# A change to a kernel

A Trainium2 kernel in raw Bass. Each change is traced through the code before it is run; then its result is given, and at the end why.

## The inputs

From the reference program:

~~~python
kernel_name = 'mk_seq_postln_d4_jaxref_r8_89b6f9'
~~~

The reference program's inputs, by name, type and shape:

~~~text
L0_attn_x: float32 [8, 512, 128]
L0_attn_W_disp: float32 [128, 256]
L0_attn_W_val: float32 [128, 128]
L0_attn_rel_pos_emb: float32 [64, 16]
L0_attn_W_strain: float32 [16, 16]
L0_attn_W_pos: float32 [16, 16]
L0_attn_W_bond: float32 [16, 1]
L0_attn_W_dmg: float32 [16, 16]
L0_attn_b_dmg: float32 [16]
L0_attn_W_dmg_out: float32 [16, 1]
L0_attn_b_dmg_out: float32 [1]
L0_attn_W_cproj: float32 [128, 128]
L0_ffn_Wr: float32 [128, 8]
L0_ffn_Wg: float32 [8, 128, 64]
L0_ffn_Wu: float32 [8, 128, 64]
L0_ffn_Wd: float32 [8, 64, 128]
L0_ffn_Sg: float32 [128, 128]
L0_ffn_Su: float32 [128, 128]
L0_ffn_Sd: float32 [128, 128]
L0_ffn_expert_bias: float32 [8]
L1_attn_w_qkv: float32 [128, 384]
L1_attn_w_out: float32 [128, 128]
L1_attn_b_out: float32 [128]
L1_ffn_gate_w: float32 [8, 128]
L1_ffn_experts_gate_up: float32 [8, 352, 128]
L1_ffn_experts_down: float32 [8, 128, 176]
L1_ffn_shared_gate_w: float32 [352, 128]
L1_ffn_shared_up_w: float32 [352, 128]
L1_ffn_shared_down_w: float32 [128, 352]
L1_ffn_shared_expert_gate_w: float32 [1, 128]
L2_attn_W_q: float32 [128, 128]
L2_attn_W_k: float32 [128, 128]
L2_attn_W_v: float32 [128, 128]
L2_ffn_gate_w: float32 [32, 128]
L2_ffn_w1: float32 [32, 128, 96]
L2_ffn_w3: float32 [32, 128, 96]
L2_ffn_w2: float32 [32, 96, 128]
L2_ffn_e_bias: float32 [32]
L3_attn_Wq: float32 [128, 128]
L3_attn_Wk: float32 [128, 128]
L3_attn_Wv: float32 [128, 128]
L3_attn_Wo: float32 [128, 128]
L3_attn_lambda_q1: float32 [4]
L3_attn_lambda_k1: float32 [4]
L3_attn_lambda_q2: float32 [4]
L3_attn_lambda_k2: float32 [4]
L3_attn_subln_g: float32 [8]
L3_ffn_wqkv: float32 [2, 128, 1536]
L3_ffn_q_scale: float32 [2, 64]
L3_ffn_k_scale: float32 [2, 64]
L3_ffn_wo: float32 [2, 512, 128]
L3_ffn_ln_g: float32 [2, 128]
L3_ffn_ln_b: float32 [2, 128]
L3_ffn_w1: float32 [2, 128, 682]
L3_ffn_b1: float32 [2, 682]
L3_ffn_w2: float32 [2, 341, 128]
L3_ffn_b2: float32 [2, 128]
~~~

## The kernel

This version passes the check below. Parts that the changes do not touch are left out, as marked.

~~~python
import math
from contextlib import ExitStack
import numpy as np
import concourse.bass as bass
from concourse import mybir
F32 = mybir.dt.float32
BF16 = mybir.dt.bfloat16
ALU = mybir.AluOpType
ACT = mybir.ActivationFunctionType
AX = mybir.AxisListType.X
P = 128
NB = 8
T = 512
TT = T // P
NTOK = NB * T // P
BIG = 1e30
LAMBDA_INIT = 0.8 - 0.6 * math.exp(-0.3 * 12)
STAGES = (0, 7)
class Signals:
    def __init__(self, sem, per):
        self.sem, self.per = sem, per
    def wait(self, eng, turn, n):
        eng.wait_ge(self.sem, turn * self.per + n)
class Stage:
    def __init__(self, nc, ctx):
        self.nc, self.ctx, self.sems = nc, ctx, []
        ctx.callback(self.clear)
    CLEARED = []
    def clear(self):
        for sem in Stage.CLEARED:
            self.nc.release_semaphore(sem)
        Stage.CLEARED = list(self.sems)
        for sem in self.sems:
            self.nc.gpsimd.sem_clear(sem)
    def sb(self, name, shape, dt=F32):
        return self.ctx.enter_context(self.nc.sbuf_tensor(name, shape, dt))
    def sem(self, name):
        self.sems.append(self.nc.alloc_semaphore(name))
        return self.sems[-1]
    def sig(self, name, per):
        return Signals(self.sem(name), per)
def layernorm(nc, tag, X, Y, PS, C):
    with ExitStack() as ctx:
# ... lines 44 to 53 left out
        spread = s.sem(f"{tag}_spread")
        block = ctx.enter_context(nc.Block())
        @block.tensor
        def _(pe):
# ... lines 58 to 66 left out
            for n in range(NTOK):
                mm = pe.matmul(PS[:, n // TT, bass.ts(n % TT, P)], rstd[:, n:n + 1].to_broadcast([P, P]),
                               C["ident"], start=True, stop=True)
                if n % TT == TT - 1:
                    mm.then_inc(spread, 1)
        @block.vector
        def _(dve):
            with dve.Fori(0, NB) as b:
                dve.wait_ge(mean_ready, b + 1)
                dve.tensor_tensor(Y[:, b, :], Y[:, b, :], PS[:, b, :], ALU.subtract).then_inc(centred, 1)
            dve.wait_ge(var_ready, 1)
            dve.tensor_scalar(std[:, :], PS[:, 0, 0:NTOK], 1e-5, None, ALU.add).then_inc(eps_added, 1)
            dve.wait_ge(std_ready, 1)
            dve.reciprocal(rstd[:, :], std[:, :]).then_inc(rstd_ready, 1)
            with dve.Fori(0, NB) as b:
                dve.wait_ge(spread, b + 1)
                dve.tensor_tensor(X[:, b, :], Y[:, b, :], PS[:, b, :], ALU.mult)
        @block.scalar
        def _(act):
            with act.Fori(0, NB) as b:
                act.wait_ge(centred, b + 1)
                act.activation(X[:, b, :], Y[:, b, :], ACT.Square).then_inc(squared, 1)
            act.wait_ge(eps_added, 1)
            act.activation(std[:, :], std[:, :], ACT.Sqrt).then_inc(std_ready, 1)
def moe(nc, tag, X, Y, PS, C, W, kind, E, K, NT):
    EW = E + (1 if kind in ("top_softmax", "softmax_top") else 0)
    NV = E + 8 - K
    NR = W["router"].shape[1]
    SENT, PICKED = -3e38, 3e38
    with ExitStack() as ctx:
# ... lines 97 to 125 left out
        LOG = PS[:, 0:2, :].rearrange("p a b -> p (a b)")[:, 0:NTOK * 32].rearrange("p (n e) -> p n e", e=32)
        @block.sync
        def _(sp):
            C["load"](sp, tag)
        @block.gpsimd
        def _(pool):
            pool.memset(parts[:, :, :], 0.0).then_inc(cleared, 1)
            pool.memset(vals[:, :, E:NV], SENT).then_inc(cleared, 1)
        @block.tensor
        def _(pe):
# ... lines 136 to 141 left out
            for b in range(NB):
                TP = PS[:, b, 0:T // 2].bitcast(BF16)
# ... lines 144 to 147 left out
            def down(b, f):
                hid_ready.wait(pe, b, f + 1)
                if f == 0:
                    out_kept.wait(pe, b, 0)
                pe.matmul(PS[:, 6, :], W["down"][:, bass.ts(f, P)], hid[:, f % 3, :],
                          start=(f == 0), stop=(f == NT - 1)).then_inc(hid_used.sem, 1)
# ... lines 154 to 170 left out
        def _(act):
            if kind == "top_softmax":
                act.wait_ge(exp_in, 1)
                act.activation(score[:, :, :], score[:, :, :], ACT.Exp).then_inc(exp_out, 1)
            elif kind == "softmax_top":
                act.wait_ge(exp_in, 1)
                act.activation(score[:, :, :], score[:, :, :], ACT.Exp).then_inc(exp_out, 1)
# ... lines 178 to 190 left out
        def _(dve):
            chain = [0]
            def then(ins):
                chain[0] += 1
                ins.then_inc(step, 1)
                dve.wait_ge(step, chain[0])
            def over(a, n):
                return a.rearrange("p (n o) -> p n o", o=1).to_broadcast([P, NTOK, n])
            C["weights"](dve, tag)
            dve.wait_ge(logits_ready, 1)
            if kind == "top_softmax":
                bias = W["bias"].rearrange("p (o e) -> p o e", o=1).to_broadcast([P, NTOK, E])
                dve.wait_ge(cleared, 2)
                then(dve.tensor_tensor(vals[:, :, 0:E], LOG[:, :, 0:E], bias, ALU.add))
                pick_from = vals
            elif kind == "softmax_top":
                then(dve.tensor_reduce(tot[:, :], LOG[:, :, 0:E], AX, ALU.max))
                then(dve.tensor_tensor(score[:, :, 0:E], LOG[:, :, 0:E], over(tot[:, :], E), ALU.subtract))
# ... lines 209 to 214 left out
            else:
                bias = W["bias"].rearrange("p (o e) -> p o e", o=1).to_broadcast([P, NTOK, E])
                dve.wait_ge(exp_out, 1)
                dve.wait_ge(cleared, 2)
                then(dve.tensor_tensor(vals[:, :, 0:E], score[:, :, 0:E], bias, ALU.add))
            for n in range(NTOK):
                m = dve.max(top[:, n, :], vals[:, n, 0:E])
# ... lines 222 to 227 left out
            if kind == "top_softmax":
# ... lines 229 to 231 left out
                source = score
            elif kind == "softmax_top":
                source = vals
            else:
# ... lines 236 to 241 left out
            if kind == "top_softmax":
                then(dve.memset(wt[:, :, E:EW], 1.0))
            elif kind == "softmax_top":
                then(dve.tensor_scalar(score[:, :, E:EW], score[:, :, E:EW], 1.0, None, ALU.add))
                then(dve.reciprocal(wt[:, :, E:EW], score[:, :, E:EW]))
# ... lines 247 to 272 left out
                dve.tensor_tensor(Y[:, b, :], X[:, b, :], PS[:, 6, :], ALU.add).then_inc(out_kept.sem, 1)
TERMS = [(0, 0), (0, 1), (1, 0), (0, 2), (2, 0), (1, 1)]
def attn(nc, tag, X, Y, PS, C, W, causal):
    D = 8 if causal else 4
    SW = 64 if causal else 32
    HG = P // SW
    NG = 8
    NO = NG * HG // 4
    MR = 6 * D
    NU = TT * HG
    NPR = HG // 2
    STEPS = NG * TT
    with ExitStack() as ctx:
        s = Stage(nc, ctx)
        xs = s.sb(f"{tag}_xs", [P, T])
        qk = s.sb(f"{tag}_qk", [P, 2, T])
        rot = s.sb(f"{tag}_rot", [P, 2, T])
        qk_parts = s.sb(f"{tag}_qk_parts", [P, 3, 2, T], BF16)
        q_str = s.sb(f"{tag}_q_str", [P, NG, T], BF16)
        k_str = s.sb(f"{tag}_k_str", [P, NG, T], BF16)
        q_max = s.sb(f"{tag}_q_max", [P, 2, T], BF16)
        v_aug = s.sb(f"{tag}_v_aug", [P, TT, 16, 32])
        mx = s.sb(f"{tag}_mx", [P, 2, TT, HG])
        mx_rest = s.sb(f"{tag}_mx_rest", [P, TT, HG])
        neg_max = s.sb(f"{tag}_neg_max", [P, 2, TT, P], BF16)
        probs = s.sb(f"{tag}_probs", [P, 3, HG, T])
        o_raw = s.sb(f"{tag}_o_raw", [P, NO, T])
        rsum = s.sb(f"{tag}_rsum", [P, 2, T])
        oc = s.sb(f"{tag}_oc", [P, 2, T])
        sq = s.sb(f"{tag}_sq", [P, T])
        lam = s.sb(f"{tag}_lam", [P, 8])
        set_up = s.sem(f"{tag}_set_up")
        lam_in = s.sem(f"{tag}_lam_in")
        lam_exp = s.sem(f"{tag}_lam_exp")
        lam_step = s.sem(f"{tag}_lam_step")
        xs_ready = s.sig(f"{tag}_xs_ready", 1)
        qk_ready = s.sig(f"{tag}_qk_ready", 1)
        v_ready = s.sig(f"{tag}_v_ready", 1)
        v_kept = s.sig(f"{tag}_v_kept", 1)
        split_step = s.sig(f"{tag}_split_step", 6 if not causal else 5)
        parts_ready = s.sig(f"{tag}_parts_ready", 1)
        spread = s.sig(f"{tag}_spread", 2 * NG)
        q_kept = s.sig(f"{tag}_q_kept", NG)
        k_kept = s.sig(f"{tag}_k_kept", NG)
        scored = s.sig(f"{tag}_scored", NG * NU)
        maxed = s.sig(f"{tag}_maxed", NG * NU)
        max_step = s.sig(f"{tag}_max_step", 3 * NG)
        neg_ready = s.sig(f"{tag}_neg_ready", NG)
        neg_turned = s.sig(f"{tag}_neg_turned", NG)
        q_max_ready = s.sig(f"{tag}_q_max_ready", NG)
        shifted = s.sig(f"{tag}_shifted", STEPS * NPR)
        exped = s.sig(f"{tag}_exped", STEPS * NPR)
        pv_done = s.sig(f"{tag}_pv_done", STEPS)
        o_kept = s.sig(f"{tag}_o_kept", NO)
        gathered = s.sig(f"{tag}_gathered", 1)
        post = s.sig(f"{tag}_post", 1 if causal else 7)
        squares = s.sig(f"{tag}_squares", 1)
        ms_ready = s.sig(f"{tag}_ms_ready", 1)
# ... lines 331 to 335 left out
        NEGT = PS[:, 7, 0:T // 2].bitcast(BF16)
        def o_tile(g):
            return (g // 2, (g % 2) * 2) if causal else (g, 0)
        def head_v(g, j):
            return 2 * g + j if causal else 4 * (g % 4) + j
        def keys(tt):
            return (tt + 1) * P if causal else T
        def first_query(st):
            return st * P if causal else 0
        def keep_o(act, b, g):
            o, slot = o_tile(g)
            if slot + HG == 4:
                pv_done.wait(act, b, (g + 1) * TT)
                act.activation(o_raw[:, o, :], PS[:, 6, :], ACT.Copy).then_inc(o_kept.sem, 1)
        @block.sync
        def _(sp):
            C["load"](sp, tag)
        @block.gpsimd
        def _(pool):
            pool.memset(neg_max[:, :, :, :], 0.0).then_inc(set_up, 1)
            pool.memset(v_aug[:, :, :, :], 0.0).then_inc(set_up, 1)
            pool.wait_ge(set_up, 2)
            pool.memset(v_aug[:, :, :, 8:9], 1.0).then_inc(set_up, 1)
        @block.tensor
        def _(pe):
            C["weights"](pe, tag)
            def pass1(b, g, tt):
                for j in range(HG):
                    u = g * NU + tt * HG + j
                    if u >= 2:
                        maxed.wait(pe, b, u - 1)
                    strip = slice(SW * j, SW * (j + 1))
                    n = keys(tt)
                    mm = pe.matmul(PS[:, u % 2, 0:n], q_str[strip, g, bass.ts(tt, P)], k_str[strip, g, 0:n],
                                   start=True, stop=not causal)
                    if causal:
                        mm = pe.matmul(PS[:, u % 2, tt * P:n], C["ident_bf"], W["mask"],
                                       start=False, stop=True)
                    mm.then_inc(scored.sem, 1)
            def pass2(b, g, st):
                if st == 0:
                    q_max_ready.wait(pe, b, g + 1)
                t0 = first_query(st)
                for pr in range(NPR):
                    v = (g * TT + st) * NPR + pr
                    if v >= 2:
                        exped.wait(pe, b, v - 1)
                    for j in (2 * pr, 2 * pr + 1):
                        bank = 2 + 2 * (v % 2) + j % 2
                        strip = slice(SW * j, SW * (j + 1))
                        mm = pe.matmul(PS[:, bank, 0:T - t0], k_str[strip, g, bass.ts(st, P)],
                                       q_max[strip, g % 2, t0:T], start=True, stop=not causal)
                        if causal:
                            mm = pe.matmul(PS[:, bank, 0:P], C["ident_bf"], W["mask_t"], start=False, stop=True)
                    mm.then_inc(shifted.sem, 1)
            def pv(b, g, st):
                o, slot = o_tile(g)
                exped.wait(pe, b, (g * TT + st + 1) * NPR)
                if st == 0 and slot == 0 and o > 0:
                    o_kept.wait(pe, b, o)
                t0 = first_query(st)
                for j in range(HG):
                    at = 32 * (slot + j)
                    mm = pe.matmul(PS[at:at + 32, 6, t0:T], v_aug[:, st, head_v(g, j), :],
                                   probs[:, (g * TT + st) % 3, j, 0:T - t0], start=(st == 0), stop=(st == TT - 1))
                mm.then_inc(pv_done.sem, 1)
            def turn_max(b, g):
                neg_ready.wait(pe, b, g + 1)
                if g >= 1:
                    q_max_ready.wait(pe, b, g)
                for tt in range(TT):
                    mm = pe.transpose(NEGT[:, bass.ts(tt, P)], neg_max[:, g % 2, tt, :], C["ident_bf"])
                mm.then_inc(neg_turned.sem, 1)
            with pe.Fori(0, NB) as b:
                done.wait(pe, b, 0)
                for n, name in enumerate(["q", "k"] if causal else ["q", "k", "q_sw", "k_sw"]):
                    mm = pe.matmul(PS[:, n, :], W[name], X[:, b, :], start=True, stop=True)
                mm.then_inc(qk_ready.sem, 1)
                xs_ready.wait(pe, b, 1)
                for st in range(TT):
                    mm = pe.matmul(PS[:, 7, bass.ts(st, P)], xs[:, bass.ts(st, P)], W["v"], start=True, stop=True)
                mm.then_inc(v_ready.sem, 1)
                parts_ready.wait(pe, b, 1)
                for g in range(NG):
                    for n, kept in enumerate((q_kept, k_kept)):
                        if g >= 2:
                            kept.wait(pe, b, g - 1)
                        for i in range(3):
                            at = ((n * 3 + i) * NG + g) * P
                            mm = pe.matmul(PS[:, 2 + 2 * n + g % 2, :], W["strips"][:, at:at + P],
                                           qk_parts[:, i, n, :], start=(i == 0), stop=(i == 2))
                        mm.then_inc(spread.sem, 1)
                q_kept.wait(pe, b, NG)
                k_kept.wait(pe, b, NG)
                v_kept.wait(pe, b, 1)
                for g in range(2):
                    for tt in range(TT):
                        pass1(b, g, tt)
                turn_max(b, 0)
                for g in range(NG):
                    for st in range(TT):
                        if g + 2 < NG:
                            pass1(b, g + 2, st)
                        pass2(b, g, st)
                        if (g, st) > (0, 0):
                            pv(b, *((g, st - 1) if st else (g - 1, TT - 1)))
                        if st == 1 and g + 1 < NG:
                            turn_max(b, g + 1)
                pv(b, NG - 1, TT - 1)
                o_kept.wait(pe, b, NO)
                maxed.wait(pe, b, NG * NU)
                for par in range(NO // 4):
                    for n, name in enumerate(("pick_o", "pick_sum")):
                        for i in range(4):
                            mm = pe.matmul(PS[32 * i:32 * i + 32, 2 * par + n, :], W[name],
                                           o_raw[:, 4 * par + i, :], start=True, stop=True)
                mm.then_inc(gathered.sem, 1)
                if not causal:
                    squares.wait(pe, b, 1)
                    pe.matmul(PS[:, 4, :], W["mean8"], sq[:, :], start=True, stop=True).then_inc(ms_ready.sem, 1)
                o_ready.wait(pe, b, 1)
                pe.matmul(PS[:, 5, :], W["out"], oc[:, 0, :], start=True, stop=True).then_inc(projected.sem, 1)
        @block.scalar
        def _(act):
            C["weights"](act, tag)
            if not causal:
                act.wait_ge(lam_in, 1)
                act.activation(lam[:, 2:4], lam[:, 0:2], ACT.Exp).then_inc(lam_exp, 1)
            with act.Fori(0, NB) as b:
                done.wait(act, b, 0)
                act.activation(xs[:, :], X[:, b, :], ACT.Copy).then_inc(xs_ready.sem, 1)
                for g in range(NG):
                    spread.wait(act, b, 2 * g + 2)
                    act.activation(k_str[:, g, :], PS[:, 4 + g % 2, :], ACT.Identity, bias=W["ones_rows"])\
                       .then_inc(k_kept.sem, 1)
                for g in range(NG):
                    for st in range(TT):
                        n = T - first_query(st)
                        step = g * TT + st
                        if step >= 3:
                            pv_done.wait(act, b, step - 2)
                        for pr in range(NPR):
                            v = step * NPR + pr
                            shifted.wait(act, b, v + 1)
                            bank = 2 + 2 * (v % 2)
                            act.activation(probs[:, step % 3, 2 * pr:2 * pr + 2, 0:n], PS[:, bank:bank + 2, 0:n],
                                           ACT.Exp).then_inc(exped.sem, 1)
                        if st == 0 and g > 0:
                            keep_o(act, b, g - 1)
                keep_o(act, b, NG - 1)
                if not causal:
                    post.wait(act, b, 5)
                    act.activation(sq[:, :], oc[:, 0, :], ACT.Square).then_inc(squares.sem, 1)
                    ms_ready.wait(act, b, 1)
                    act.activation(rsum[:, 0, :], PS[:, 4, :], ACT.Sqrt, bias=W["eps"]).then_inc(rms_ready.sem, 1)
        @block.vector
        def _(dve):
            C["weights"](dve, tag)
            if not causal:
                for n in range(2):
                    dve.tensor_tensor(sq[:, 4 * n:4 * n + 4], W["lam_q"][:, 4 * n:4 * n + 4],
# ... lines 497 to 506 left out
            def maxima(b, g, tt):
                for j in range(HG):
                    u = g * NU + tt * HG + j
                    scored.wait(dve, b, u + 1)
                    if tt == 0 and j == 0 and g >= 2:
                        max_step.wait(dve, b, 3 * (g - 1))
                    dve.tensor_reduce(mx[:, g % 2, tt, j:j + 1], PS[:, u % 2, 0:keys(tt)], AX, ALU.max)\
                       .then_inc(maxed.sem, 1)
            def negate(b, g):
                rows = neg_max[:, g % 2, :, :].rearrange("p t (j w) -> p t j w", w=SW)
                maxed.wait(dve, b, (g + 1) * NU)
                if g >= 2:
# ... lines 519 to 531 left out
            def add_max(b, g):
                neg_turned.wait(dve, b, g + 1)
                if g >= 2:
                    shifted.wait(dve, b, (g - 1) * TT * NPR)
                dve.tensor_tensor(q_max[:, g % 2, :], q_str[:, g, :], NEGT, ALU.add).then_inc(q_max_ready.sem, 1)
            with dve.Fori(0, NB) as b:
                qk_ready.wait(dve, b, 1)
                done.wait(dve, b, 0)
                if causal:
                    dve.tensor_scalar(qk[:, 0, :], PS[:, 0, :], float(D) ** -0.5, None, ALU.mult)\
                       .then_inc(split_step.sem, 1)
# ... lines 543 to 556 left out
                   .then_inc(split_step.sem, 1)
                split_step.wait(dve, b, n + 2)
                dve.tensor_copy(qk_parts[:, 1, :, :], qk[:, :, :]).then_inc(split_step.sem, 1)
                split_step.wait(dve, b, n + 3)
                dve.tensor_tensor(qk_parts[:, 2, :, :], qk[:, :, :], qk_parts[:, 1, :, :], ALU.subtract)\
                   .then_inc(parts_ready.sem, 1)
                v_ready.wait(dve, b, 1)
                dve.tensor_copy(v_aug[:, :, :, 0:8].rearrange("p s h e -> p (s h) e"),
                                PS[:, 7, :].rearrange("p (sh e) -> p sh e", e=8)).then_inc(v_kept.sem, 1)
                for g in range(NG):
                    spread.wait(dve, b, 2 * g + 1)
                    dve.tensor_copy(q_str[:, g, :], PS[:, 2 + g % 2, :]).then_inc(q_kept.sem, 1)
                for g in range(2):
                    for tt in range(TT):
                        maxima(b, g, tt)
                    negate(b, g)
                q_kept.wait(dve, b, NG)
                add_max(b, 0)
                for g in range(NG):
                    for st in range(TT):
                        if g + 2 < NG:
                            maxima(b, g + 2, st)
                        if st == 1 and g + 1 < NG:
                            add_max(b, g + 1)
                    if g + 2 < NG:
                        negate(b, g + 2)
                gathered.wait(dve, b, 1)
                if causal:
                    dve.reciprocal(rsum[:, 0, :], PS[:, 1, :]).then_inc(post.sem, 1)
                    post.wait(dve, b, 1)
# ... lines 587 to 609 left out
def attn0(nc, tag, X, Y, PS, C, W, scratch):
    W1 = 63
    NQ, NK, H = 4, 4, 8
    NCH = 2 * NQ * NK
    RING = 3
    GATE = ACT.Gelu
    with ExitStack() as ctx:
# ... lines 617 to 678 left out
        TILE = 16 * 2 * 64 * P
        def chunk(n):
            return n // 16, (n // 4) % 4, n % 4
        def batches(eng, body, tail):
            body(0, 0, None, 1)
            body(1, 1, 0, 2)
            with eng.Fori(1, NB // 2 - 1) as i:
                body(i * 2, 0, i * 2 - 1, i * 2 + 1)
                body(i * 2 + 1, 1, i * 2, i * 2 + 2)
            body(NB - 2, 0, NB - 3, NB - 1)
            body(NB - 1, 1, NB - 2, None)
            tail(NB - 1, 1)
        def plan(n):
            if n in (1, 3, 5, 7):
                return "soften", (n - 1) // 2
            if n == 9:
                return "exp", 0
            if n in (14, 17, 20, 23):
                return "combine", (n - 14) // 3
            if n == 26:
                return "finish", 0
            if n == 28:
                return "project", 0
            return None, 0
        def damage(eng, par, n):
            g, q, k = chunk(n)
            d0 = 16 * q + k
            row = d_pad[:, par, g, :]
            part = [row.ap[0][0], row.ap[0][1]]
            later = bass.AP(tensor=row.tensor, offset=row.offset + d0, ap=[part, [4, 4], [1, T]])
            own = bass.AP(tensor=row.tensor, offset=row.offset + W1, ap=[part, [0, 4], [1, T]])
            return eng.tensor_tensor(dmg[:, n % RING, :, :], later, own, ALU.subtract)
# ... lines 711 to 749 left out
            def body(b, par, before, after):
                d_kept.wait(pool, b, 1)
                for n in range(NCH):
                    g, q, k = chunk(n)
                    if k == 3:
                        continue
                    if n >= RING:
                        dmg_used.wait(pool, b, n - RING + 1)
                    else:
                        dmg_used.wait(pool, b, 0)
                    damage(pool, par, n).then_inc(dmg_in_pool.sem, 1)
# ... lines 761 to 787 left out
            def soften(b, par, tt):
                logit_ready.wait(pe, b, 8)
                if tt >= 1:
                    centred.wait(pe, b, tt)
                for g in range(2):
                    for q in range(NQ):
                        mm = pe.transpose(PS[:, 4 + g, bass.ts(q, P)], logit[:, par, 4 * g + q, bass.ts(tt, P)],
                                          C["ident"])
                mm.then_inc(turned.sem, 1)
# ... lines 797 to 822 left out
            def finish(b):
                o_kept.wait(pe, b, TT)
                pe.matmul(PS[:, 5, :], W["c_proj"], o_t[:, :], start=True, stop=True).then_inc(projected.sem, 1)
# ... lines 826 to 852 left out
            def tail(b, par):
                for tt in range(TT):
                    soften(b, par, tt)
                for tt in range(TT):
                    combine(b, par, tt)
                finish(b)
# ... lines 859 to 865 left out
            def project(b, par):
                v_ready.wait(act, b, 0)
                act.activation(x_pad[:, W1:W1 + T], X[:, b, :], ACT.Copy).then_inc(x_kept.sem, 1)
                disp_ready.wait(act, b, 1)
                act.activation(disp[:, :, :], PS[:, 4:6, :], ACT.Copy).then_inc(disp_kept.sem, 1)
                v_ready.wait(act, b, 1)
                act.activation(v_tok[:, par, :, :].rearrange("p j c -> p (j c)"),
                               PS[:, 6:8, :].rearrange("p a c -> p (a c)"), ACT.Copy).then_inc(v_kept.sem, 1)
            def exps(b):
                centred.wait(act, b, TT)
                act.activation(probs[:, :, :, :], probs[:, :, :, :], ACT.Exp).then_inc(exped.sem, 1)
            def combine(b, tt):
                for r in (0, 2):
                    band_turned.wait(act, b, 4 * tt + r + 1)
                    if tt >= 1:
                        pv_done.wait(act, b, tt)
                    else:
                        pv_done.wait(act, b, 0)
                    act.activation(band_t[:, 4 * r:4 * r + 4, :], PS[:, 6, :].rearrange("p (h t) -> p h t", h=4),
                                   ACT.Copy).then_inc(band_kept_act.sem, 1)
            def to_tanh(b, gq):
                dmg_used.wait(act, b, 4 * gq + 4)
                if gq >= 2:
                    logit_ready.wait(act, b, gq - 1)
                else:
                    logit_ready.wait(act, b, 0)
                act.activation(tanh[:, gq % 2, :], PS[:, 2 + gq % 2, :], ACT.Tanh, bias=b_half[:, :], scale=0.5)\
                   .then_inc(tanh_ready.sem, 1)
# ... lines 894 to 914 left out
            def tail(b, par):
                exps(b)
                for tt in range(TT):
                    combine(b, tt)
# ... lines 919 to 929 left out
            def project(b, par):
                a_ready.wait(dve, b, 1)
                dve.tensor_copy(a_pad[:, par, :, W1:W1 + T], PS[:, 6:8, :]).then_inc(a_kept.sem, 1)
                d_ready.wait(dve, b, 1)
                dve.tensor_copy(d_pad[:, par, :, W1:W1 + T], PS[:, 4:6, :]).then_inc(d_kept.sem, 1)
# ... lines 935 to 954 left out
            def sums(b):
                exped.wait(dve, b, 1)
                dve.tensor_reduce(tot[:, :, :], probs[:, :, :, :], AX, ALU.add).then_inc(summed.sem, 1)
                summed.wait(dve, b, 1)
                dve.reciprocal(rtot[:, :, :], tot[:, :, :]).then_inc(inverted.sem, 1)
# ... lines 960 to 974 left out
            def finish(b):
                projected.wait(dve, b, 1)
                dve.tensor_tensor(Y[:, b, :], X[:, b, :], PS[:, 5, :], ALU.add).then_inc(y_done.sem, 1)
            def to_logit(b, par, gq):
                bond_used.wait(dve, b, 4 * gq + 4)
                tanh_ready.wait(dve, b, gq + 1)
                dve.scalar_tensor_tensor(logit[:, par, gq, :], tanh[:, gq % 2, :], -5.0, PS[:, gq % 2, :],
                                         ALU.mult, ALU.add).then_inc(logit_ready.sem, 1)
# ... lines 983 to 1014 left out
            def tail(b, par):
                for tt in range(TT):
                    soften(b, tt)
                sums(b)
                for tt in range(TT):
                    combine(b, tt)
                finish(b)
            project(0, 0)
            batches(dve, body, tail)
def attn2(nc, tag, X, Y, PS, C, W):
    with ExitStack() as ctx:
# ... lines 1026 to 1041 left out
        spread = s.sig(f"{tag}_spread", 1)
# ... lines 1043 to 1048 left out
        def _(sp):
            C["load"](sp, tag)
        @block.tensor
        def _(pe):
            C["weights"](pe, tag)
            with pe.Fori(0, NB) as b:
# ... lines 1055 to 1065 left out
                for n in range(2):
                    for t in range(TT):
                        col = 4 * n + t
                        mm = pe.matmul(PS[:, 4 + n, bass.ts(t, P)], rnorm[:, col:col + 1].to_broadcast([P, P]),
                                       C["ident"], start=True, stop=True)
                mm.then_inc(spread.sem, 1)
        @block.scalar
        def _(act):
            with act.Fori(0, NB) as b:
                done.wait(act, b, 0)
                projected.wait(act, b, 1)
                for n in range(2):
                    act.activation(sq[:, n, :], PS[:, n, :], ACT.Square).then_inc(squared.sem, 1)
                act.activation(v_sb[:, :], PS[:, 2, :], ACT.Copy).then_inc(copied.sem, 1)
                act.activation(q_sb[:, :], PS[:, 0, :], ACT.Copy).then_inc(copied.sem, 1)
                summed.wait(act, b, 1)
                act.activation(norm[:, :], PS[:, 3, 0:8], ACT.Sqrt).then_inc(norm_ready.sem, 1)
        @block.vector
        def _(dve):
            with dve.Fori(0, NB) as b:
# ... lines 1086 to 1092 left out
                dve.reciprocal(rnorm[:, :], norm[:, :]).then_inc(rnorm_ready.sem, 1)
                spread.wait(dve, b, 1)
                kv_ready.wait(dve, b, 1)
                scaled_ready.wait(dve, b, 0)
# ... lines 1097 to 1105 left out
def local_ffn(nc, tag, X, Y, PS, C, W):
    HID_T = 3
    HALVES = 2 * TT
    LANES = 2
    with ExitStack() as ctx:
        s = Stage(nc, ctx)
        def bufs(name, shape):
            return [s.sb(f"{tag}_{name}{g}", shape) for g in range(LANES)]
        def sigs(name, per):
            return [s.sig(f"{tag}_{name}{g}", per) for g in range(LANES)]
# ... lines 1116 to 1186 left out
        def w(l, name):
            return W[f"{name}{l}"]
        def head(n, sl):
            return 4 * (n % 2) + 2 * (sl % 2) + sl // 2
        def keys(tt):
            return (slice(0, P), slice(P, 2 * P)) if tt == 0 else (slice(tt * P - 64, (tt + 1) * P), slice(64, 2 * P))
        def probs_of(g, n):
            return probs[g][:, 4 * (n % 2):4 * (n % 2) + 4, :]
        @block.sync
        def _(sp):
            C["load"](sp, tag)
# ... lines 1198 to 1216 left out
            def bank(g, n):
                return PS[:, 4 * g + n, :]
            def norm_sums(g, t, i):
                squared[g].wait(pe, t, i + 1)
                for tt in range(TT):
                    mm = pe.matmul(bank(g, 2)[:, bass.ts(tt, 16)], sq[g][:, i % 2, bass.ts(tt, P)],
                                   W["head_sum"][:, bass.ts(i, 16)], start=(i == 0 and tt == 0), stop=(i == 7 and tt == TT - 1))
                mm.then_inc(sq_used[g].sem, 1)
# ... lines 1225 to 1240 left out
            def turn(g, t, n):
                probs_ready[g].wait(pe, t, n + 1)
                if n >= 1:
                    o_kept[g].wait(pe, t, n)
                for hd in range(4):
                    for kt in range(0 if n >= 2 else 1, 2):
                        at = (hd * 2 + kt) * P
                        mm = pe.transpose(bank(g, 2 + at // T)[:, at % T:at % T + P],
                                          probs_of(g, n)[:, hd, bass.ts(kt, P)], C["ident"])
                mm.then_inc(turned[g].sem, 1)
            def pv(g, t, n):
                tt = n // 2
                turned_kept[g].wait(pe, t, n + 1)
                kts = range(0 if tt else 1, 2)
                for sl in range(4):
                    hd = head(n, sl)
                    rows = slice(64 * (hd % 2), 64 * (hd % 2) + 64)
                    for kt in kts:
                        mm = pe.matmul(PS[rows, 4 * g + 2, bass.ts(hd // 2 % 2, P)],
                                       v[g][:, tt - 1 + kt, bass.ts(hd, 64)], probs_t[g][:, sl, kt, :],
                                       start=(kt == kts[0]), stop=(kt == 1))
                mm.then_inc(pv_done[g].sem, 1)
            def ffn_down(g, t, l, i):
                gated_ready[g].wait(pe, t, i + 1)
                mm = pe.matmul(bank(g, 2), w(l, "w2")[:, bass.ts(i, P)], gated[g][:, i, :],
                               start=(i == 0), stop=(i == HID_T - 1))
                if i == HID_T - 1:
                    mm.then_inc(ffn_out[g].sem, 1)
# ... lines 1269 to 1355 left out
        def _(act):
            C["weights"](act, tag)
            def bank(g, n):
                return PS[:, 4 * g + n, :]
# ... lines 1360 to 1372 left out
            def keep_turned(g, t, n):
                turned[g].wait(act, t, n + 1)
                if n >= 1:
                    pv_done[g].wait(act, t, n)
                lo = 0 if n >= 2 else 1
                act.activation(probs_t[g][:, :, lo:2, :],
                               PS[:, 4 * g + 2:4 * g + 4, :].rearrange("p a (h k i) -> p (a h) k i", k=2, i=P)[:, :, lo:2, :],
                               ACT.Copy).then_inc(turned_kept[g].sem, 1)
            lanes = range(LANES)
            with act.Fori(0, NB // LANES) as c:
                for l in range(2):
# ... lines 1384 to 1413 left out
                    for i in range(HID_T):
                        for g in lanes:
                            hidden[g].wait(act, t, i + 1)
                            act.activation(gelu[g][:, i, :], bank(g, 1), ACT.Gelu,
                                           bias=w(l, "b1g")[:, i:i + 1]).then_inc(gelu_ready[g].sem, 1)
        @block.vector
        def _(dve):
# ... lines 1421 to 1423 left out
            def bank(g, n):
                return PS[:, 4 * g + n, :]
            def shift(g, sig):
                dve.tensor_copy(h[g][0:64, :], z[g][0:64, :]).then_inc(sig[g].sem, 1)
                dve.tensor_copy(h[g][64:P, 1:T], z[g][64:P, 0:T - 1]).then_inc(sig[g].sem, 1)
            def maxima(g, t, n):
                tt = n // 2
                js, cols = keys(tt)
                scored[g].wait(dve, t, n + 1)
                src = PS[:, 4 * g:4 * g + 2, :].rearrange("p a (h j) -> p (a h) j", j=256)[:, :, cols]
                dve.tensor_reduce(mx[g][:, :], src, AX, ALU.max).then_inc(maxed[g].sem, 1)
                maxed[g].wait(dve, t, n + 1)
                rn = rnorm8[g][:, tt * 16 + 4 * (n % 2):tt * 16 + 4 * (n % 2) + 4].rearrange("p (y x) -> p x y", x=2)
                dve.scalar_tensor_tensor(nmx[g][:, :].rearrange("p (x y) -> p x y", x=2),
                                         mx[g][:, :].rearrange("p (x y) -> p x y", x=2), -1.0, rn,
                                         ALU.mult, ALU.mult).then_inc(negated[g].sem, 1)
            def normalise(g, t, n):
                js, cols = keys(n // 2)
                exped[g].wait(dve, t, n + 1)
                dve.reciprocal(rtot[g][:, :], tot[g][:, n % 2, :]).then_inc(inverted[g].sem, 1)
                inverted[g].wait(dve, t, n + 1)
                pr = probs_of(g, n)[:, :, cols]
                dve.tensor_tensor(pr, pr, rtot[g][:, :].rearrange("p (h o) -> p h o", o=1)
                                  .to_broadcast([P, 4, cols.stop - cols.start]), ALU.mult)\
                   .then_inc(probs_ready[g].sem, 1)
            def keep_o(g, t, n):
                pv_done[g].wait(dve, t, n + 1)
                dve.tensor_copy(o[g][:, 2 * (n % 2):2 * (n % 2) + 2, bass.ts(n // 2, P)],
                                bank(g, 2)[:, 0:2 * P].rearrange("p (i q) -> p i q", i=2)).then_inc(o_kept[g].sem, 1)
            lanes = range(LANES)
            with dve.Fori(0, NB // LANES) as c:
                for l in range(2):
# ... lines 1456 to 1463 left out
                    for i in range(8):
                        for g in lanes:
# ... lines 1466 to 1469 left out
                            qs = w(l, "q_scale") if i < 4 else w(l, "k_scale")
                            tab = slice(0, T) if i < 4 else slice(T, 2 * T)
                            dve.scalar_tensor_tensor(rot[g][:, 0, :], bank(g, 0), qs[:, 0:1], cos[:, tab],
                                                     ALU.mult, ALU.mult).then_inc(rot1[g].sem, 1)
# ... lines 1474 to 1542 left out
class Pack:
    def __init__(self):
        self.items, self.cols = [], 0
    def add(self, name, array):
        self.items.append((name, array, self.cols))
        self.cols += array.shape[1]
    def data(self, dtype):
        out = np.zeros((P, self.cols), dtype)
        for _, a, at in self.items:
            out[:a.shape[0], at:at + a.shape[1]] = a
        return out
def moe_sel(sizes, dtype):
    units = np.concatenate([np.full(n, e) for e, n in enumerate(sizes)])
    nt = -(-len(units) // P)
    sel = np.zeros((96, nt * P), dtype)
    for part in range(3):
        sel[32 * part + units, np.arange(len(units))] = 1
    return sel
def tiles_of(w, nt):
    out = np.zeros((nt * P, w.shape[1]), w.dtype)
    out[:w.shape[0]] = w
    return out.reshape(nt, P, w.shape[1]).transpose(1, 0, 2).reshape(P, -1)
def padded(w, cols):
    out = np.zeros((w.shape[0], cols), w.dtype)
    out[:, :w.shape[1]] = w
    return out
def lay_out(a, bf):
    fs, bs = {}, {}
    def stage(name):
        fs[name], bs[name] = Pack(), Pack()
        return fs[name], bs[name]
    f, h = stage("const")
    f.add("inv_d", np.full((P, P), 1.0 / P, np.float32))
    f.add("ident", np.eye(P, dtype=np.float32))
    h.add("ident_bf", np.eye(P).astype(bf))
    f, h = stage("m0")
    E, D, F = a["L0_ffn_Wg"].shape
    nt = (E * F + 128) // P
    f.add("router", a["L0_ffn_Wr"])
    f.add("bias", np.tile(a["L0_ffn_expert_bias"], (P, 1)))
# ... lines 1583 to 1588 left out
    E, I = gu.shape[0], gu.shape[1] // 2
    SI = a["L1_ffn_shared_gate_w"].shape[0]
# ... lines 1591 to 1598 left out
    E, D, I = a["L2_ffn_w1"].shape
    nt = E * I // P
    f.add("router", a["L2_ffn_gate_w"].T)
    f.add("bias", np.tile(a["L2_ffn_e_bias"], (P, 1)))
# ... lines 1603 to 1606 left out
    more_layout(a, bf, stage)
    return fs, bs
def strips(heads, D, SW, bf):
    out = np.zeros((P, 2, 3, len(heads), P), bf)
    for g, hs in enumerate(heads):
        for j, h in enumerate(hs):
            for term, parts in enumerate(TERMS):
                for e in range(D):
                    for n in range(2):
                        out[h * D + e, n, parts[n], g, j * SW + term * D + e] = 1
    return out.reshape(P, -1)
def attn_common(f, h, D, SW, heads, bf):
    ones = np.zeros((P, 1), np.float32)
    for j in range(P // SW):
        ones[j * SW + 6 * D:j * SW + 6 * D + 3] = 1
    f.add("ones_rows", ones)
    h.add("strips", strips(heads, D, SW, bf))
    pick_o, pick_sum = np.zeros((P, 32), np.float32), np.zeros((P, 32), np.float32)
    for j in range(4):
        for e in range(8):
            pick_o[32 * j + e, 8 * j + e] = 1
            pick_sum[32 * j + 8, 8 * j + e] = 1
    f.add("pick_o", pick_o)
    f.add("pick_sum", pick_sum)
def more_layout(a, bf, stage):
    f, h = stage("a1")
    w = a["L1_attn_w_qkv"]
    f.add("q", w[:, :P])
    f.add("k", w[:, P:2 * P])
# ... lines 1636 to 1650 left out
    attn_common(f, h, 4, 32, [[2 * (4 * (g % 4) + j) + g // 4 for j in range(4)] for g in range(8)], bf)
    pos = np.arange(T, dtype=np.float32)[:, None]
    freq = np.float32(1.0) / np.float32(0.0001) ** (np.float32(2.0) * np.arange(2, dtype=np.float32) / np.float32(4))
    ang = (pos * freq.astype(np.float32)).astype(np.float32)
    pair = (np.arange(P) % 4) // 2
    cos = np.cos(ang).astype(np.float32).T[pair]
    sin = np.sin(ang).astype(np.float32).T[pair] * np.where(np.arange(P) % 2 == 0, -1, 1)[:, None]
    f.add("cos", np.concatenate([cos * 0.5, cos], 1).astype(np.float32))
    f.add("sin", np.concatenate([sin * 0.5, sin], 1).astype(np.float32))
    f.add("lam_q", np.tile(np.concatenate([a["L3_attn_lambda_q1"], a["L3_attn_lambda_q2"]]), (P, 1)))
    f.add("lam_k", np.tile(np.concatenate([a["L3_attn_lambda_k1"], a["L3_attn_lambda_k2"]]), (P, 1)))
    f.add("subln", np.tile(a["L3_attn_subln_g"], 16)[:, None])
    f.add("eps", np.full((P, 1), 1e-5, np.float32))
    mean8 = np.kron(np.eye(16, dtype=np.float32), np.full((8, 8), 1 / 8, np.float32))
    f.add("mean8", mean8)
    rest_layout(a, bf, stage)
def rest_layout(a, bf, stage):
    f, h = stage("a2")
    for name, w in (("q", "W_q"), ("k", "W_k"), ("v", "W_v")):
        f.add(name, a[f"L2_attn_{w}"].T)
    f.add("ones", np.ones((P, 1), np.float32))
    f, h = stage("f3")
    wqkv = a["L3_ffn_wqkv"]
    swap = np.arange(512) // 64 * 64 + (np.arange(512) % 64 + 32) % 64
    swap64 = (np.arange(64) + 32) % 64
    for l in range(2):
# ... lines 1677 to 1680 left out
        for name, key in (("q_scale", "L3_ffn_q_scale"), ("k_scale", "L3_ffn_k_scale")):
            sc = a[key][l]
            f.add(f"{name}{l}", np.stack([np.tile(sc, 2), np.tile(sc[swap64], 2)], 1))
# ... lines 1684 to 1693 left out
        f.add(f"b2{l}", a["L3_ffn_b2"][l][:, None])
    head_sum, head_bc = np.zeros((P, 8, 16), np.float32), np.zeros((16, 8, P), np.float32)
    for i in range(8):
        for c in range(P):
# ... lines 1698 to 1700 left out
    f.add("head_bc", head_bc.reshape(16, -1))
    half = np.arange(0, 64, 2, dtype=np.float32)
    inv = (np.float32(1.0) / np.float32(10000.0) ** (half / np.float32(64))).astype(np.float32)
    t = np.arange(T, dtype=np.float32)
    fr = (t[:, None] * inv[None]).astype(np.float32)
    base = ((half + np.float32(0.4 * 64)) / np.float32(1.4 * 64)).astype(np.float32)
    power = ((t - T // 2) / np.float32(32)).astype(np.float32)
    sc = (base[None] ** power[:, None]).astype(np.float32)
    row = np.arange(P) % 32
    sign = np.where(np.arange(P) % 64 < 32, -1, 1)[:, None].astype(np.float32)
    cos, sin, sc = np.cos(fr).T[row], np.sin(fr).T[row] * sign, sc.T[row]
    f.add("cos", np.concatenate([cos * sc, cos / sc], 1).astype(np.float32))
    f.add("sin", np.concatenate([sin * sc, sin / sc], 1).astype(np.float32))
    j = np.arange(2 * P)[None, :] - P
    i = np.arange(P)[:, None]
    h.add("mask", np.where((i < j) | (i > j + 64), -BIG, 0.0).astype(bf))
    first_layout(a, bf, stage)
def first_layout(a, bf, stage):
# ... lines 1719 to 1721 left out
    def blocks(w):
        out = np.zeros((8, 16, 8, 16), np.float32)
        for i in range(8):
            out[i, :, i, :] = w
        return out.reshape(P, P)
    f.add("strain", blocks(a["L0_attn_W_strain"]))
    f.add("dmg", blocks(a["L0_attn_W_dmg"]))
    f.add("w_pos", np.tile(a["L0_attn_W_pos"], (1, 8)))
    f.add("rel", a["L0_attn_rel_pos_emb"].T)
    f.add("b_dmg", np.tile(a["L0_attn_b_dmg"], 8)[:, None])
    f.add("b_out", np.tile(a["L0_attn_b_dmg_out"], P)[:, None])
    for name, key in (("w_bond", "L0_attn_W_bond"), ("w_dmg_out", "L0_attn_W_dmg_out")):
        out = np.zeros((8, 16, 4, 4, 8), np.float32)
        for k in range(4):
            for i in range(8):
# ... lines 1737 to 1739 left out
    d = (np.arange(T) // 8)[None, :]
    m = np.where(np.arange(P)[:, None] - 63 + d < 0, -BIG, 0.0).astype(np.float32)
    f.add("mask", np.concatenate([m, m], 1))
def build(nc, x_d, out_d, f_d, b_d, fs, bs, stages):
    Stage.CLEARED = []
    with ExitStack() as top:
        X = top.enter_context(nc.sbuf_tensor("X", [P, NB, T], F32))
        Y = top.enter_context(nc.sbuf_tensor("Y", [P, NB, T], F32))
        PS = top.enter_context(nc.psum_tensor("PS", [P, NB, T], F32))
        x_loaded = top.enter_context(nc.semaphore("x_loaded"))
        stored = top.enter_context(nc.semaphore("stored"))
        def load(eng, name):
            wf, wb, sem, _ = bufs[name]
            eng.dma_start(wf[:, :], f_d[name]).then_inc(sem, 16)
            if name in b_d:
                eng.dma_start(wb[:, :], b_d[name]).then_inc(sem, 16)
        def weights(eng, name):
            eng.wait_ge(bufs[name][2], 32 if name in b_d else 16)
        def hold(ctx, name):
            wf = ctx.enter_context(nc.sbuf_tensor(f"w_{name}", [P, fs[name].cols], F32))
            wb = ctx.enter_context(nc.sbuf_tensor(f"wb_{name}", [P, max(bs[name].cols, 1)], BF16))
            sem = top.enter_context(nc.semaphore(f"{name}_weights"))
            views = {k: wf[0:v.shape[0], at:at + v.shape[1]] for k, v, at in fs[name].items}
            views |= {k: wb[0:v.shape[0], at:at + v.shape[1]] for k, v, at in bs[name].items}
            bufs[name] = (wf, wb, sem, views)
            return views
        scratch = nc.dram_tensor("scratch", (TT * 16 * 2 * 64 * P,), F32, kind="Internal").ap()
        first, last = stages
        bufs = {}
        C = dict(hold(top, "const"), weights=weights, load=load)
# ... lines 1770 to 1772 left out
            def _(sp):
                sp.dma_start(X[:, :, :], x_d.rearrange("p (b t) -> p b t", b=NB)).then_inc(x_loaded, 16)
                load(sp, "const")
                sp.wait_ge(x_loaded, 16)
                weights(sp, "const")
# ... lines 1778 to 1795 left out
            def _(sp):
                sp.dma_start(out_d.rearrange("p (b t) -> p b t", b=NB), X[:, :, :]).then_inc(stored, 16)
                sp.wait_ge(stored, 16)
def kernel(**inputs):
# ... lines 1800 to 1809 left out
    x_d = nc.dram_tensor("x_dram", x.shape, F32, kind="ExternalInput").ap()
    for name in fs:
        arrays[f"{name}_f_dram"] = fs[name].data(np.float32)
        f_d[name] = nc.dram_tensor(f"{name}_f_dram", (P, fs[name].cols), F32, kind="ExternalInput").ap()
        if bs[name].cols:
            arrays[f"{name}_b_dram"] = bs[name].data(bf)
            b_d[name] = nc.dram_tensor(f"{name}_b_dram", (P, bs[name].cols), BF16, kind="ExternalInput").ap()
    out_d = nc.dram_tensor("out_dram", (P, NB * T), F32, kind="ExternalOutput").ap()
# ... lines 1818 to 1821 left out
~~~

## The check

Each version is built for the chip and then run in the instruction-level simulator with its race detector on. The run must end, and the outputs must be finite and agree with the reference within bounds. A version can fail by a data race, a semaphore race, a deadlock, NaN or inf, wrong values, a read of memory that it has not written, or a refusal by the build. The simulator fills memory that was never written with NaN and refuses most reads of bytes that still belong to an earlier tile.

## Change 1, to the kernel above

~~~diff
--- before.py
+++ after.py
@@ -282,6 +282,7 @@
     NU = TT * HG
     NPR = HG // 2
     STEPS = NG * TT
+    KA = HG * 3 // 4 if HG > 2 else HG
     with ExitStack() as ctx:
         s = Stage(nc, ctx)
         xs = s.sb(f"{tag}_xs", [P, T])
@@ -289,7 +290,7 @@
         rot = s.sb(f"{tag}_rot", [P, 2, T])
         qk_parts = s.sb(f"{tag}_qk_parts", [P, 3, 2, T], BF16)
         q_str = s.sb(f"{tag}_q_str", [P, NG, T], BF16)
-        k_str = s.sb(f"{tag}_k_str", [P, NG, T], BF16)
+        k_str = s.sb(f"{tag}_k_str", [P, NG, HG, T], BF16)
         q_max = s.sb(f"{tag}_q_max", [P, 2, T], BF16)
         v_aug = s.sb(f"{tag}_v_aug", [P, TT, 16, 32])
         mx = s.sb(f"{tag}_mx", [P, 2, TT, HG])
@@ -313,7 +314,8 @@
         parts_ready = s.sig(f"{tag}_parts_ready", 1)
         spread = s.sig(f"{tag}_spread", 2 * NG)
         q_kept = s.sig(f"{tag}_q_kept", NG)
-        k_kept = s.sig(f"{tag}_k_kept", NG)
+        k_kept = s.sig(f"{tag}_k_kept", NG * KA)
+        k_kept_dve = s.sig(f"{tag}_k_kept_dve", NG * (HG - KA))
         scored = s.sig(f"{tag}_scored", NG * NU)
         maxed = s.sig(f"{tag}_maxed", NG * NU)
         max_step = s.sig(f"{tag}_max_step", 3 * NG)
@@ -364,9 +366,8 @@
                     u = g * NU + tt * HG + j
                     if u >= 2:
                         maxed.wait(pe, b, u - 1)
-                    strip = slice(SW * j, SW * (j + 1))
                     n = keys(tt)
-                    mm = pe.matmul(PS[:, u % 2, 0:n], q_str[strip, g, bass.ts(tt, P)], k_str[strip, g, 0:n],
+                    mm = pe.matmul(PS[:, u % 2, 0:n], q_str[:, g, bass.ts(tt, P)], k_str[:, g, j, 0:n],
                                    start=True, stop=not causal)
                     if causal:
                         mm = pe.matmul(PS[:, u % 2, tt * P:n], C["ident_bf"], W["mask"],
@@ -382,9 +383,8 @@
                         exped.wait(pe, b, v - 1)
                     for j in (2 * pr, 2 * pr + 1):
                         bank = 2 + 2 * (v % 2) + j % 2
-                        strip = slice(SW * j, SW * (j + 1))
-                        mm = pe.matmul(PS[:, bank, 0:T - t0], k_str[strip, g, bass.ts(st, P)],
-                                       q_max[strip, g % 2, t0:T], start=True, stop=not causal)
+                        mm = pe.matmul(PS[:, bank, 0:T - t0], k_str[:, g, j, bass.ts(st, P)],
+                                       q_max[:, g % 2, t0:T], start=True, stop=not causal)
                         if causal:
                             mm = pe.matmul(PS[:, bank, 0:P], C["ident_bf"], W["mask_t"], start=False, stop=True)
                     mm.then_inc(shifted.sem, 1)
@@ -417,16 +417,22 @@
                 mm.then_inc(v_ready.sem, 1)
                 parts_ready.wait(pe, b, 1)
                 for g in range(NG):
-                    for n, kept in enumerate((q_kept, k_kept)):
-                        if g >= 2:
-                            kept.wait(pe, b, g - 1)
+                    for n in range(2):
+                        if g >= 2 and n == 0:
+                            q_kept.wait(pe, b, g - 1)
+                        elif g >= 2:
+                            k_kept.wait(pe, b, (g - 1) * KA)
+                            if KA < HG:
+                                k_kept_dve.wait(pe, b, (g - 1) * (HG - KA))
                         for i in range(3):
                             at = ((n * 3 + i) * NG + g) * P
                             mm = pe.matmul(PS[:, 2 + 2 * n + g % 2, :], W["strips"][:, at:at + P],
                                            qk_parts[:, i, n, :], start=(i == 0), stop=(i == 2))
                         mm.then_inc(spread.sem, 1)
                 q_kept.wait(pe, b, NG)
-                k_kept.wait(pe, b, NG)
+                k_kept.wait(pe, b, NG * KA)
+                if KA < HG:
+                    k_kept_dve.wait(pe, b, NG * (HG - KA))
                 v_kept.wait(pe, b, 1)
                 for g in range(2):
                     for tt in range(TT):
@@ -466,8 +472,10 @@
                 act.activation(xs[:, :], X[:, b, :], ACT.Copy).then_inc(xs_ready.sem, 1)
                 for g in range(NG):
                     spread.wait(act, b, 2 * g + 2)
-                    act.activation(k_str[:, g, :], PS[:, 4 + g % 2, :], ACT.Identity, bias=W["ones_rows"])\
-                       .then_inc(k_kept.sem, 1)
+                    for j in range(KA):
+                        act.activation(k_str[:, g, j, :], PS[:, 4 + g % 2, :], ACT.Identity,
+                                       bias=W["ones_rows"][:, j:j + 1], scale=W["strip_rows"][:, j:j + 1])\
+                           .then_inc(k_kept.sem, 1)
                 for g in range(NG):
                     for st in range(TT):
                         n = T - first_query(st)
@@ -566,6 +574,11 @@
                 for g in range(NG):
                     spread.wait(dve, b, 2 * g + 1)
                     dve.tensor_copy(q_str[:, g, :], PS[:, 2 + g % 2, :]).then_inc(q_kept.sem, 1)
+                    if KA < HG:
+                        spread.wait(dve, b, 2 * g + 2)
+                    for j in range(KA, HG):
+                        dve.tensor_scalar(k_str[:, g, j, :], PS[:, 4 + g % 2, :], W["strip_rows"][:, j:j + 1],
+                                          W["ones_rows"][:, j:j + 1], ALU.mult, ALU.add).then_inc(k_kept_dve.sem, 1)
                 for g in range(2):
                     for tt in range(TT):
                         maxima(b, g, tt)
@@ -1616,10 +1629,12 @@
                         out[h * D + e, n, parts[n], g, j * SW + term * D + e] = 1
     return out.reshape(P, -1)
 def attn_common(f, h, D, SW, heads, bf):
-    ones = np.zeros((P, 1), np.float32)
+    ones, strip = np.zeros((2, P, P // SW), np.float32)
     for j in range(P // SW):
-        ones[j * SW + 6 * D:j * SW + 6 * D + 3] = 1
+        ones[j * SW + 6 * D:j * SW + 6 * D + 3, j] = 1
+        strip[j * SW:(j + 1) * SW, j] = 1
     f.add("ones_rows", ones)
+    f.add("strip_rows", strip)
     h.add("strips", strips(heads, D, SW, bf))
     pick_o, pick_sum = np.zeros((P, 32), np.float32), np.zeros((P, 32), np.float32)
     for j in range(4):
~~~

### Trace

1. The hunks in order.
   - `KA = HG * 3 // 4 if HG > 2 else HG`: 3 for the non-causal stage (HG=4), 2 for the causal one (HG=2).
   - `k_str` gains a head axis: `[P, NG, HG, T]` in BF16.
   - `k_kept` now counts `NG * KA`. The new `k_kept_dve` counts `NG * (HG - KA)`.
   - `pass1` and `pass2` contract over all 128 partitions with `k_str[:, g, j, ...]`. Output banks 0/1 and 2..5 stay.
   - The PE spread loop and the gate after it wait on both kept signals.
   - ACT writes heads 0..KA-1 of `k_str` from bank `4 + g % 2`, with pointer bias and scale.
   - DVE writes heads KA..HG-1 from that same bank.
   - `ones_rows` becomes `[P, P // SW]`, and `strip_rows` of the same shape is added.

2. Is there space? `k_str` grows from 8 KiB to 32 KiB per partition when HG=4, and to 16 KiB when HG=2. The non-causal tiles in KiB are xs 2, qk 4, rot 4, qk_parts 6, q_str 8, k_str 32, q_max 2, v_aug 8, neg_max 2, probs 24, o_raw 16, rsum 4, oc 4, sq 2, about 118. X and Y add 32, and strips add 12 (6144 BF16 columns). The float weights shown (q, k, their swaps, v, out, cos, sin, mean8) come to about 12, and the constants to 1.25. The sum is near 176 KiB against about 208 KiB usable. The call that holds a stage's weights is not printed, but the margin is over 30 KiB.

3. Do the full-height matmuls give the same scores? Head j of `k_str` is `strip * PS + ones`. Outside strip j both factors are 0, so those rows are 0. Rows `j*SW+6*D` to `+2` hold 0 from the strips product plus 1, as before. `q_str` is copied over all 128 rows from a complete matmul output, so the foreign rows are finite. `q_max` adds NEGT, the transpose of `neg_max`, which `pool.memset(neg_max[:, :, :, :], 0.0)` initialises. Finite times 0 adds nothing. `negate` is partly left out, but it fills the same rows as in the passing version. Shapes are `[128,128]` by `[128,n]` with n at most 512, both BF16, so each fits one bank. The scores keep their values.

4. Are the new operands legal and written? `ones, strip = np.zeros((2, P, P // SW), ...)` unpacks into two arrays, each with `P // SW` = HG columns, so `[:, j:j + 1]` stays in range for every j. `f.add("strip_rows", strip)` places the name in the pack, and `views` exposes it. Both readers execute `C["weights"]` before the loop: `C["weights"](act, tag)` and `C["weights"](dve, tag)`. ScalarE takes bias and scale as `[128,1]` pointers. DVE takes two F32 pointer scalars of one dtype, with one tensor input from PSUM. The output is BF16 in SBUF, so the narrow PSUM write rule is not touched.

5. Counts, HG=4. Per b, ACT increments `k_kept` 8*3 = 24 times, matching `NG * KA`. DVE increments `k_kept_dve` 8 times, matching 8*(4-3). At g=2, PE waits for `(g - 1) * KA` = 3 and for 1, which are exactly the reads of bank 4 for g=0. At g=5 it waits for 12 and 4, covering g=3 on bank 5. At g=7 it waits for 18 and 6, covering g=5. The final gate needs 24 and 8. With HG=2, KA=2: 16 increments, and the second semaphore has per 0, is never incremented, and is guarded by `if KA < HG`. Each semaphore has a single incrementing engine, so no wait can be met by a mixture.

6. Can the order deadlock? PE issues q then k for g, each incrementing `spread`. DVE waits 2g+1, copies q, waits 2g+2, then copies head 3. PE at g=2 needs `q_kept` 1 and later `k_kept_dve` 1, both reachable from spreads 1 and 2. ACT needs only the even spread counts. The chain advances at g=0, g=4 and g=7.

7. Is the rewrite of `k_str` at b+1 ordered after the reads of b? The new DVE write follows `spread.wait(dve, b, 2 * g + 2)`. That increment sits on a PE matmul behind all of the previous `pass1` and `pass2`, and the Trainium skill's TensorE page states that matmuls complete in program order. The reads at b+1 follow the two final gates. Writes by ACT and DVE go to different j, so they share no bytes.

8. Banks 4 and 5 against later PE writes: `pass2` with v=1 writes 4 and 5 only after `k_kept.wait(pe, b, NG * KA)` and `k_kept_dve.wait(...)`. That pair is closed.

9. What orders the two readers of one bank? For g=0, ACT passes `spread.wait(act, b, 2 * g + 2)` at count 2 and issues three 512-column reads of `PS[:, 4 + g % 2, :]`, bank 4. DVE passes the same count 2 after its q copy and reads `PS[:, 4 + g % 2, :]`, also bank 4, over all four quadrants. ACT has no wait on `k_kept_dve`, and DVE has none on `k_kept`. PE's waits come only two groups later, so they order neither against the other. The same holds for bank 5 at g=1, bank 4 at g=4 and bank 5 at g=7.

10. Does it matter that both are reads? The Trainium skill's PSUM page says two different engines on one bank and quadrant at once collide, ScalarE read with VectorE read included: an error is raised and readers mostly get wrong data. ACT streams three reads of the bank, while DVE starts its own after one q copy, so overlap is likely as well as unordered. In the old code this bank had ACT as its only reader. Elsewhere in the printed attention code the two engines are on separate banks at a time: DVE on 0/1 for `maxima`, ACT on 2..5 for `Exp`.

11. In the causal stage KA equals HG, `range(KA, HG)` is empty, and bank 4/5 keeps one reader. The fault is limited to the non-causal stage.

12. Weighing: space, values, operand rules, counts and reuse of `k_str` all close. What remains is the pair in step 9, unordered on every group of the non-causal stage. The values would be right in a model that ignores bank ports, so the doubt is whether the detector counts read against read. The forecast is a PSUM bank conflict between the ACT and DVE reads of bank `4 + g % 2`.

Verdict before the run: it fails with a data race (chance of passing: 40 in 100).

### Result

The version failed with a data race.

~~~text
PsumBankConflict: PSUM bank conflict (core 0): Activation READ(PS) and the earlier DVE READ(PS) both use PSUM bank 4, partitions 0-31, and nothing orders them: the earlier instruction is DVE instruction #3543 and engine Activation is only synchronized with DVE instructions through #3540.
Prior Instruction I-14585 : DVE TensorScalarPtr wait:S[a3_spread]>=R[DVE_tmp_14582] out=[dt.bfloat16@a3_k_str_set+1536:[[16384, 128], [1, 512]]] in=[dt.float32@PS_set+2048:[[4096, 128], [1, 512]], dt.float32@w_a3_set+775:[[3034, 128], [1, 1]], dt.float32@w_a3_set+771:[[3034, 128], [1, 1]]] op0=AluOpType.mult reverse0=False op1=AluOpType.add reverse1=False apply_transpose=False is_tensor_scalar_addr=False is_scalar_tensor_tensor=False is_tensor_tensor_scan=False negate_second_output=False  update:S[a3_k_kept_dve]++1
Current Instruction I-14106 : ACT Activation wait:S[a3_spread]>=R[Activation_tmp_14103] out=[dt.bfloat16@a3_k_str_set:[[16384, 128], [1, 512]]] in=[dt.float32@PS_set+2048:[[4096, 128], [1, 512]], dt.float32@w_a3_set+768:[[3034, 128], [1, 1]], dt.float32@w_a3_set+772:[[3034, 128], [1, 1]], 0] func=ActivationFunctionType.Identity  update:S[a3_k_kept]++1
~~~

## Trying a fix

Step 9 found it: the message pairs DVE's head-3 read of bank 4 (`a3_k_str_set+1536`) with Activation's head-0 read, both at g=0; Activation is synchronized only through DVE #3540, not #3543. DVE must wait for ACT's `KA` reads; PE's existing waits already protect bank reuse.

~~~diff
--- before.py
+++ after.py
@@ -577,4 +577,5 @@
                     if KA < HG:
                         spread.wait(dve, b, 2 * g + 2)
+                        k_kept.wait(dve, b, (g + 1) * KA)
                     for j in range(KA, HG):
                         dve.tensor_scalar(k_str[:, g, j, :], PS[:, 4 + g % 2, :], W["strip_rows"][:, j:j + 1],
~~~

DVE now reads after ACT's three reads of the same group. ACT's next use of that bank follows PE's wait on `k_kept_dve`; group g+1 uses the other bank. The target is at most 24 per turn, matching `NG * KA`, and inside this loop ACT waits on DVE only through PE, for DVE work that comes before the new wait of the same group, so no cycle appears. Later `k_kept` increments follow the counted ones on ACT. A hidden value or ordering fault remains possible, but the printed code shows none. Chance of passing: 88 in 100.

The patched version passed the check.

The pass confirms that the added wait orders the reported pair and exposes no further failure in the check; the patched version was not run on a chip. It cures the fault. It gives up the overlap of DVE's head-3 read with ACT's three reads in the same group, while work on neighbouring groups may still overlap. The kept `spread` wait before it is redundant, since `k_kept` implies it.

## Why change 1 failed

The Trainium skill's PSUM page decides the case: two engines on one bank and quadrant at once collide, reads included. On a chip, overlapping reads raise `PSUM_COLLISION` and mostly return wrong data. That overlap is likely here, not run. Before the change ACT alone read banks 4 and 5 in this phase, so two readers needed no order.

The trace in hindsight. The forecast before the first run was right, and by the real cause. Steps 9 and 10 decided it and hold: the reads had no order, and a read against a read counts as a conflict.

The doubt in step 12, whether the detector counts such a pair, is settled by "Activation READ(PS) and the earlier DVE READ(PS)". The recount agrees with steps 2 and 5: 118 KiB of tiles, about 175 KiB in all, and 24 and 8 increments per batch.

Steps 2 and 3 rested partly on left-out lines, the weight holding call and `negate`. The pass of the patched version supports both for the simulator.

To carry over. When ScalarE and VectorE both access the same 32-partition quadrant of one PSUM bank, even if both only read, look for waits, direct or through another engine, that order the two accesses against each other. Waits that only make TensorE wait for both before reusing the bank do not do this.
